# A change to a kernel

A Trainium2 kernel in raw Bass. Each change is traced through the code before it is run; then its result is given, and at the end why.

## The inputs

From the reference program:

~~~python
kernel_name = 'mk_hybrid_d1_jaxref_r8_90fca9'
~~~

The reference program's inputs, by name, type and shape:

~~~text
L0_attn_a_x: float32 [4, 1024, 128]
L0_attn_a_omega_proj_w: float32 [2016, 128]
L0_attn_a_omega_proj_b: float32 [2016]
L0_attn_a_omega_out_w: float32 [128, 64]
L0_attn_a_omega_out_b: float32 [128]
L0_attn_a_vq_proj_in_w: float32 [64, 128]
L0_attn_a_vq_proj_in_b: float32 [64]
L0_attn_a_vq_proj_out_w: float32 [128, 64]
L0_attn_a_vq_proj_out_b: float32 [128]
L0_attn_a_codebook: float32 [32, 64]
L0_attn_a_omega_mix: float32 []
L0_attn_a_vq_mix: float32 []
L0_attn_a_norm_w: float32 [128]
L0_attn_b_Wq: float32 [16, 8, 128]
L0_attn_b_bq: float32 [16, 8]
L0_attn_b_Wk: float32 [16, 8, 128]
L0_attn_b_bk: float32 [16, 8]
L0_attn_b_Wv: float32 [16, 8, 128]
L0_attn_b_bv: float32 [16, 8]
L0_attn_b_Wo: float32 [128, 128]
L0_attn_b_bo: float32 [128]
L0_ffn_router_w: float32 [8, 128]
L0_ffn_w1: float32 [8, 128, 256]
L0_ffn_w2: float32 [8, 256, 128]
~~~

## The kernel

This version passes the check below. Parts that the changes do not touch are left out, as marked.

~~~python
from contextlib import ExitStack
import concourse.bass as bass
from concourse import mybir
ALU = mybir.AluOpType
ACT = mybir.ActivationFunctionType
AX = mybir.AxisListType
F32 = mybir.dt.float32
F32R = mybir.dt.float32r
I32 = mybir.dt.int32
U32 = mybir.dt.uint32
P = 128
B, L, D = 4, 1024, 128
TPB = L // P
BLK = 512
NBLK = B * L // BLK
TPK = BLK // P
LNA = 4
RMA = 2
OD = 64
VD, VC = 64, 32
E, HID = 8, 256
CH = HID // P
H, DH = 16, 8
HG = 4
NG = H // HG
RB = 32
STEPS = 2 * TPB
BSTEPS = NG * STEPS
LN_EPS, RMS_EPS, NORM_EPS = 1e-5, 1e-6, 1e-12
RSQRT_MAGIC = 1597463007.0
OMEGA_HALF = OD * OD // 2
C_ID, C_NMQ, C_NMK, C_IOTA, C_ONE, C_END = 0, 128, 129, 130, 162, 163
def ds(start, n):
    return bass.ds(start, n)
class Chain:
    def __init__(self, eng, sem):
        self.eng, self.sem, self.n, self.base = eng, sem, 0, 0
    def __call__(self, ins):
        self.n += 1
        ins.then_inc(self.sem, 1)
        self.eng.wait_ge(self.sem, self.base + self.n)
    def enter(self, rounds_done, per_round):
        self.base, self.n0 = rounds_done * per_round, self.n
    def leave(self, rounds, per_round):
        assert self.n - self.n0 == per_round, (self.n - self.n0, per_round)
        self.base, self.n = 0, self.n0 + rounds * per_round
FFN_CHAIN = 23
ATT_CHAIN = 44
def hybrid_layer(nc, a, out):
    ctx = ExitStack()
    with ctx:
        def sb(name, shape, dt=F32):
            return ctx.enter_context(nc.sbuf_tensor(name, shape, dt))
        def ps(name, shape, dt=F32):
            return ctx.enter_context(nc.psum_tensor(name, shape, dt))
        def sem(name):
            return ctx.enter_context(nc.semaphore(name))
# ... lines 58 to 64 left out
        Q = sb("Q", [P, NG, L], F32R)
        PB = sb("PB", [P, 2, HG, BLK])
        SC = sb("SC", [P, 4096])
        VH = sb("VH", [P, 2048])
# ... lines 69 to 84 left out
        small = sb("small", [P, 64])
        ones = sb("ones", [P, P])
        wexp = sb("wexp", [P, TPK * E])
        hb = sb("hb", [P, TPK, D])
# ... lines 89 to 92 left out
        relu_b, sq_b = PB[:, 0], PB[:, 1]
        hTa = PB[:].rearrange("p a j n -> p (a j n)")
        w_om = SC[:]
        ob = SC[:, 0:1024].rearrange("p (t c) -> p t c", c=P)
        oT2 = SC[:, 1024:2048]
        MX = SC[:, 2048:2560].rearrange("p (t c) -> p t c", c=P)
        accS = SC[:, 2560:3072]
        qf = SC[:, 3072:4096].rearrange("p (u n) -> p u n", u=2)
        tA = SC[:, 0:1024].rearrange("p (u n) -> p u n", u=2)
        sqA = SC[:, 1024:1536]
        w2f = w2s[:].rearrange("p k d -> p (k d)")
        hbA = w2f.rearrange("p (r t d) -> p r t d", r=LNA, d=D)
# ... lines 105 to 134 left out
        Wouth = vgf[0:OD, 1408:1536]
        Mg = SC[:, 1536:2048].rearrange("p (b d) -> p b d", b=B)
        wpi = vgf[:, 1536:1600]
        wpo = vgf[0:VD, 1600:1728]
        code = vgf[0:VC, 1728:1792]
        coden = vgf[0:VC, 1792:1856]
        bpb = vgf[0:B, 1856:1920]
        crow = SC[:, 2048:2560].rearrange("p (b d) -> p b d", b=B)
        row = lgT[0:1, :].rearrange("p (k d) -> p k d", k=4)
        cbrow = vgf[0:1, 1920:2048]
# ... lines 145 to 154 left out
        sc4 = sb("sc4", [B, VC])
        m84 = sb("m84", [B, 8])
        ix4 = sb("ix4", [B, 8], U32)
        if4 = sb("if4", [B, 1])
        oh = sb("oh", [B, VC])
        ohT = sb("ohT", [VC, B])
        pad = sb("pad", [1, 1])
        bvc = sb("bvc", [P, 1])
        mix = small[:, 0:1]
        vqm = small[:, 1:2]
        six = ps("six", [P, 6, BLK])
        big, s1 = six[:, 0:4], six[:, 4:6]
        se = six[:, 0:2]
        sl = six[:, 0:HG]
        sm = six[:, 2:6].rearrange("p (r a) n -> p r (a n)", a=2)
        acc = ps("acc", [P, BLK])
        misc = ps("misc", [P, BLK])
        S = {n: sem(n) for n in (
            "x0_loaded", "x1_loaded", "x2_loaded", "x3_loaded", "cst_loaded", "w1_loaded", "w2_loaded",
            "wom_loaded", "vq_loaded", "attw_loaded", "wqk_loaded", "ub_loaded", "bu0_loaded", "bu1_loaded",
            "dve_step", "h_ready", "lnt_done", "ht_ready", "hlo_ready",
            "w1_split", "rw_split", "wqk_split", "km_zeroed", "pool_zeroed", "fills_done",
            "hm_ready", "vqp_done", "par_done", "par_taken", "ubt_done", "nn_ready", "om_done", "om_taken",
            "cn_ready", "cnt_done", "cnt_taken", "vsc_done", "oh_ready", "oht_done", "oht_taken", "code_done",
            "vq_ready", "crow_done", "crow_ready", "mg_ready", "cb_ready", "cbr_done", "cbr_taken", "cbb_done",
            "cbb_ready", "a2_done", "a2_sq", "t_ready", "x1_ready",
            "router_done", "lgt_stored", "lg_done", "lg_taken", "d_ready", "ed_ready",
            "hid_done", "relu_done", "sqv_done", "sqa_done", "y_done", "comb_done",
            "s2_done", "s1_done", "pv_done", "exp_done", "max_done", "acc_stored",
            "qkp_done", "qkp_taken", "qk_split", "km_stored", "mx_ready", "mxt_done", "q_shifted",
            "ot_done", "o_normed", "obt_done", "obt_stored", "wo_done", "x_added", "x_biased",
            "v_done", "v_stored", "vg_ready", "out_stored", "mx_zeroed")}
        G_ = S.__getitem__
        x_loaded = [G_(f"x{b}_loaded") for b in range(B)]
        block = ctx.enter_context(nc.Block())
        def ln_count(kind, n):
            return NBLK * kind + n + 1
        def bank_a1(n):
            return misc[:] if n % 2 == 0 else acc[:]
        @block.sync
        def _(sp):
            xv = a["x"].rearrange("b (p i) d -> p b (i d)", p=P)
            for b in range(B):
                sp.dma_start(x[:, b * L:(b + 1) * L], xv[:, b, :]).then_inc(x_loaded[b], 16)
                if b == 0:
                    sp.dma_start(cst[:], a["cst"]).then_inc(G_("cst_loaded"), 16)
            sp.dma_start(w1f.rearrange("p (e h) -> p e h", e=E),
                         a["w1"].rearrange("e d h -> d e h")).then_inc(G_("w1_loaded"), 16)
            sp.dma_start(w_om, a["w_om"]).then_inc(G_("wom_loaded"), 16)
            for dst, src in ((Wout, a["woutT"]), (wpi, a["wpiT"]), (wpo, a["wpoT"]), (code, a["cb"]),
                             (row[0:1, 0, :], a["bpo"]), (row[0:1, 1, :], a["bout"]), (row[0:1, 2, :], a["bo"]),
                             (bpc[:], a["bpi"].rearrange("a n -> n a")), (bpb, a["bpi"].broadcast_to([B, VD])),
                             (mix, a["mix"].broadcast_to([P, 1])), (vqm, a["vqm"].broadcast_to([P, 1])),
                             (nwb[:], a["nw"].broadcast_to([P, D])), (bvc[:], a["bv"].rearrange("a n -> n a"))):
                sp.dma_start(dst, src).then_inc(G_("vq_loaded"), 16)
            for dst, src in ((wqf[:, 0:NG * P], a["wqs"]), (wqf[:, NG * P:2 * NG * P], a["wks"]),
                             (rwf[:], a["rwT"])):
                sp.dma_start(dst, src).then_inc(G_("wqk_loaded"), 16)
            for dst, src in ((wvT[:], a["wvT"]), (woT[:], a["woT"]), (bqk[:, 0:NG], a["bqs"]),
                             (bqk[:, NG:2 * NG], a["bks"])):
                sp.dma_start(dst, src).then_inc(G_("attw_loaded"), 16)
            for hv in range(2):
                if hv == 0:
                    sp.wait_ge(G_("w1_split"), 2)
                else:
                    sp.wait_ge(G_("lnt_done"), NBLK)
                sp.dma_start(par_buf[hv][32:32 + B, :], a["b_om"][:, hv * OMEGA_HALF:(hv + 1) * OMEGA_HALF]
                             .broadcast_to([B, OMEGA_HALF])).then_inc(G_(f"bu{hv}_loaded"), 16)
            for hv in range(2):
                sp.wait_ge(G_("par_taken"), 4 * (hv + 1))
                for b in range(B):
                    sp.dma_start(Ub[hv * 32:(hv + 1) * 32, b, :],
                                 par_buf[hv][b:b + 1, :].rearrange("o (i j) -> o i j", j=OD)
                                 ).then_inc(G_("ub_loaded"), 16)
            sp.wait_ge(G_("ub_loaded"), 32 * B)
            sp.dma_start(w2s[:], a["w2"].rearrange("e (c h) d -> h (e c) d", c=CH)).then_inc(G_("w2_loaded"), 16)
            def spread_keys(done, g):
                for half in range(2):
                    sp.wait_ge(G_("qk_split"), 4 * done + 2 * half + 1)
                    for j in range(HG):
                        sp.dma_start(Km[RB * j:RB * (j + 1), g, j, half * BLK:(half + 1) * BLK].bitcast(F32),
                                     Kst[RB * j:RB * (j + 1), :].bitcast(F32)).then_inc(G_("km_stored"), 16)
            sp.wait_ge(G_("km_zeroed"), 1)
            spread_keys(0, 0)
            spread_keys(1, 1)
            with sp.Fori(0, B - 1) as b:
                for g in range(NG):
                    spread_keys(4 * b + g + 2, (g + 2) % NG)
            spread_keys(4 * (B - 1) + 2, 2)
            spread_keys(4 * (B - 1) + 3, 3)
            ov = out.rearrange("b (p u i) d -> p b u (i d)", p=P, u=2)
            with sp.Fori(0, B) as b:
                for u in range(2):
                    sp.wait_ge(G_("comb_done"), E * (NBLK + 2 * b + u + 1))
                    sp.dma_start(ov[:, ds(b, 1), u, :], x[:, ds(b * L + u * BLK, BLK)]
                                 .rearrange("p (o n) -> p o n", o=1)).then_inc(G_("out_stored"), 16)
            sp.wait_ge(G_("out_stored"), 16 * NBLK)
        @block.gpsimd
        def _(pl):
            pl.memset(ones[:], 1.0).then_inc(G_("fills_done"), 1)
            pl.wait_ge(G_("cst_loaded"), 16)
            pl.wait_ge(G_("w1_loaded"), 16)
            pl.tensor_copy(w1h[:], w1f).then_inc(G_("w1_split"), 1)
            pl.wait_ge(G_("w1_split"), 1)
            pl.tensor_tensor(w1l[:], w1f, w1h[:].bitcast(F32), ALU.subtract).then_inc(G_("w1_split"), 1)
            pl.wait_ge(G_("wqk_loaded"), 48)
            pl.tensor_copy(rwh[:], rwf[:]).then_inc(G_("rw_split"), 1)
            pl.wait_ge(G_("rw_split"), 1)
            pl.tensor_tensor(rwl[:], rwf[:], rwh[:].bitcast(F32), ALU.subtract).then_inc(G_("rw_split"), 1)
            for g in range(NG):
                ins = pl.memset(Km[:, g].bitcast(F32), 0.0)
            ins.then_inc(G_("km_zeroed"), 1)
            def residual_add(n):
                pl.wait_ge(G_("t_ready"), n + 1)
                pl.tensor_tensor(x[:, n * BLK:(n + 1) * BLK], x[:, n * BLK:(n + 1) * BLK], tA[:, n % 2, :],
                                 ALU.add).then_inc(G_("x1_ready"), 1)
            def low_part(kind, n):
                m = NBLK * (kind - 1) + n + 1
                pl.wait_ge(G_("ht_ready"), ln_count(kind, n))
                pl.tensor_tensor(hTl[:, ds((n % 4) * BLK, BLK)], hf_block(n), hTh[:, ds((n % 4) * BLK, BLK)]
                                 .bitcast(F32), ALU.subtract).then_inc(G_("hlo_ready"), 1)
                return m
            def hf_block(n):
                return VH[:, ds(1024 + (n % 2) * BLK, BLK)]
            for n in range(NBLK):
                residual_add(n)
                if n == NBLK - RMA - 1:
                    low_part(1, 0)
            low_part(1, 1)
            wq4 = wqf.rearrange("p (a g c) -> p a g c", a=2, g=NG)
            for s, (hi, lo) in enumerate(((wqh, wql), (wkh, wkl))):
                pl.tensor_copy(hi[:], wq4[:, s]).then_inc(G_("wqk_split"), 1)
                pl.wait_ge(G_("wqk_split"), 2 * s + 1)
                pl.tensor_tensor(lo[:], wq4[:, s], hi[:].bitcast(F32), ALU.subtract).then_inc(G_("wqk_split"), 1)
            pl.wait_ge(G_("wqk_split"), 4)
            pl.memset(Vg[:], 0.0).then_inc(G_("pool_zeroed"), 1)
            pl.memset(MX, 0.0).then_inc(G_("mx_zeroed"), 1)
            pl.wait_ge(G_("pool_zeroed"), 1)
            pl.memset(Vg[:, :, :, :, DH:DH + 1], 1.0).then_inc(G_("pool_zeroed"), 1)
            with pl.Fori(2, NBLK) as n:
                low_part(1, n)
            def bias_block(n):
                pl.wait_ge(G_("h_ready"), ln_count(2, n))
                xb = x[:, ds(n * BLK, BLK)].rearrange("p (t c) -> p t c", c=D)
                pl.tensor_tensor(xb, xb, cbb[:].rearrange("p (o c) -> p o c", o=1).broadcast_to([P, TPK, D]),
                                 ALU.add).then_inc(G_("x_biased"), 1)
            def group_values(g):
                v = Vst.rearrange("p (t h d) -> p t h d", t=TPB, d=DH)[:, :, HG * g:HG * (g + 1), :]
                pl.tensor_tensor(Vg[:, g % 2, :, :, 0:DH], v, one.broadcast_to([P, TPB, HG, DH]), ALU.mult).then_inc(G_("vg_ready"), 1)
            low_part(2, 0)
            low_part(2, 1)
            pl.wait_ge(G_("v_stored"), 2)
            pl.wait_ge(G_("pool_zeroed"), 2)
            group_values(0)
            pl.wait_ge(G_("cbb_ready"), 1)
            bias_block(0)
            bias_block(1)
            def attention_batch(b, last):
                group_values(1)
                if not last:
                    for u in range(2):
                        low_part(2, 2 * b + 2 + u)
                        bias_block(2 * b + 2 + u)
                for g in (2, 3):
                    pl.wait_ge(G_("pv_done"), BSTEPS * b + STEPS * (g - 1))
                    group_values(g)
                if not last:
                    pl.wait_ge(G_("v_stored"), 2 * b + 4)
                    pl.wait_ge(G_("pv_done"), BSTEPS * b + STEPS * 3)
                    group_values(0)
                if not last:
                    pl.wait_ge(G_("pv_done"), BSTEPS * b + BSTEPS)
            with pl.Fori(0, B - 1) as b:
                attention_batch(b, False)
            attention_batch(B - 1, True)
            low_part(3, 0)
            with pl.Fori(1, NBLK) as n:
                low_part(3, n)
        @block.scalar
        def _(act):
            def ht_out(kind, n, guard=None):
                act.wait_ge(G_("lnt_done"), ln_count(kind, n))
                if guard is not None:
                    act.wait_ge(*guard)
                act.activation(VH[:, ds(1024 + (n % 2) * BLK, BLK)], misc[:], ACT.Copy)
                act.activation(hTh[:, ds((n % 4) * BLK, BLK)], misc[:], ACT.Copy).then_inc(G_("ht_ready"), 1)
            for n in range(NBLK):
                act.wait_ge(G_("lnt_done"), ln_count(0, n))
                act.activation(hTa[:, n * BLK:(n + 1) * BLK], bank_a1(n), ACT.Copy,
                               accum_out=hsum[:, n:n + 1]).then_inc(G_("ht_ready"), 1)
            for n in range(NBLK):
                act.wait_ge(G_("a2_done"), n + 1)
                if n:
                    act.wait_ge(G_("a2_sq"), n)
                for i in range(TPK):
                    ins = act.activation(sqA[:, i * D:(i + 1) * D], big[:, n % 4, i * P:(i + 1) * P], ACT.Square,
                                         accum_out=ssq[:, n * TPK + i:n * TPK + i + 1])
                ins.then_inc(G_("a2_sq"), 1)
                if n == NBLK - RMA - 1:
                    act.wait_ge(G_("ub_loaded"), 32 * B)
                    ht_out(1, 0)
            def lo_free(kind, n):
                return G_("hlo_ready"), NBLK * (kind - 1) + n - 1
            def experts_block(f, n, last, beside=None):
                N = NBLK * f + n
                act.wait_ge(G_("router_done"), N + 1)
                act.activation(lgT[:], s1[0:E, 0, :], ACT.Copy).then_inc(G_("lgt_stored"), 1)
                for e in range(E):
                    for c in range(CH):
                        q = CH * e + c
                        act.wait_ge(G_("hid_done"), CH * E * N + q + 1)
                        if c == 0 and not (f == 0 and n_is(n, 0) and e < 2):
                            act.wait_ge(G_("sqv_done"), E * N + e - 1)
                        act.activation(relu_b[:, q % 4, :], big[:, q % 2, :], ACT.Relu
                                       ).then_inc(G_("relu_done"), 1)
                    act.wait_ge(G_("relu_done"), CH * E * N + CH * e + 2)
                    if not (f == 0 and n_is(n, 0) and e < 2):
                        act.wait_ge(G_("y_done"), E * N + e - 1)
                    act.activation(sq_b[:, 2 * (e % 2) + 1, :], relu_b[:, (CH * e + 1) % 4, :], ACT.Square
                                   ).then_inc(G_("sqa_done"), 1)
                    if e == 1:
                        act.wait_ge(G_("d_ready"), N + 1)
                        act.activation(ed[:], dd[:], ACT.Exp).then_inc(G_("ed_ready"), 1)
                    if e == 6 and not last:
                        ht_out(2 * f + 1, n + 1, lo_free(2 * f + 1, n + 1))
                    if beside:
                        beside(e)
            def n_is(n, v):
                return isinstance(n, int) and n == v
            def experts(f):
                experts_block(f, 0, False, attention_end if f else None)
                with act.Fori(1, NBLK - 1) as n:
                    experts_block(f, n, False)
                experts_block(f, NBLK - 1, True, None if f else attention_start)
            def attention_start(e):
                if e == 0:
                    act.wait_ge(G_("attw_loaded"), 64)
                    act.activation(bqs, bqk[:, 0:NG], ACT.Copy, scale=DH ** -0.5).then_inc(G_("cb_ready"), 1)
                    act.wait_ge(G_("cb_ready"), 1)
                elif e in (1, 5):
                    ht_out(2, e // 5)
                elif e in (3, 4, 7):
                    proj_out(0, {3: 0, 4: 1, 7: 2}[e], 0)
            def attention_end(e):
                if e in (2, 3):
                    output_rows(B - 1, e - 2)
            def proj_out(count, task, g):
                act.wait_ge(G_("qkp_done"), count + task + 1)
                if not (isinstance(count, int) and count + task < 1):
                    act.wait_ge(G_("qk_split"), count + task)
                bias = bqs[:, g:g + 1] if task % 2 else bqk[:, NG + g:NG + g + 1]
                scale = DH ** -0.5 if task % 2 else 1.0
                act.activation(qf[:, task % 2, :], misc[:], ACT.Identity, bias=bias, scale=scale)
                act.activation(tr[:], misc[:], ACT.Identity, bias=bias, scale=scale
                               ).then_inc(G_("qkp_taken"), 1)
            def v_out(count, r):
                act.wait_ge(G_("v_done"), count + r + 1)
                act.activation(Vst[:, r * BLK:(r + 1) * BLK], misc[:], ACT.Copy).then_inc(G_("v_stored"), 1)
# ... lines 413 to 419 left out
            def output_rows(b, r):
                act.wait_ge(G_("obt_done"), 2 * b + r + 1)
                act.activation(oT2[:, r * BLK:(r + 1) * BLK], misc[:], ACT.Copy).then_inc(G_("obt_stored"), 1)
            def attention_batch(b, first, last):
                for k in range(BSTEPS):
                    g, kk = divmod(k, STEPS)
                    for j in range(HG):
                        act.wait_ge(G_("s2_done"), HG * (BSTEPS * b + k) + j + 1)
                        if j == 0 and not (first and k < 2):
                            act.wait_ge(G_("pv_done"), BSTEPS * b + k - 1)
                        scores = sl[:, j, :] if last and g == NG - 1 else se[:, j % 2, :]
                        act.activation(PB[:, k % 2, j, :], scores, ACT.Exp).then_inc(G_("exp_done"), 1)
                    if kk in (0, 8) and k > 0:
# ... lines 433 to 443 left out
                    if not last and g in (0, 1) and kk == 14:
                        ht_out(2, 2 * b + 2 + g, (G_("hlo_ready"), NBLK + 2 * b + 1 + g))
                    if last and g == 3 and kk == 9:
                        ht_out(3, 0, (G_("v_done"), 2 * B))
            def acc_out(b, i, first=False):
                act.wait_ge(G_("pv_done"), BSTEPS * b + 8 * (i + 1))
                if not (first and i == 0):
                    act.wait_ge(G_("ot_done"), 8 * b + i)
                act.activation(accS, acc[:], ACT.Copy).then_inc(G_("acc_stored"), 1)
            attention_batch(0, True, False)
            with act.Fori(1, B - 1) as b:
# ... lines 455 to 459 left out
        def _(dve):
            link = Chain(dve, G_("dve_step"))
            def rsqrt(v, y, t):
                yi = y.bitcast(I32)
                link(dve.tensor_scalar(yi, v.bitcast(I32), 1, None, ALU.arith_shift_right))
                link(dve.tensor_scalar(yi, yi, -1.0, RSQRT_MAGIC, ALU.mult, ALU.add))
                for _ in range(3):
                    link(dve.tensor_tensor(t, y, y, ALU.mult))
                    link(dve.scalar_tensor_tensor(out=t, in0=t, scalar=-0.5, in1=v, op0=ALU.mult, op1=ALU.mult))
                    link(dve.scalar_tensor_tensor(out=y, in0=t, scalar=1.5, in1=y, op0=ALU.add, op1=ALU.mult))
            def ln_stats(n, tiles=TPK):
                for i in range(tiles):
                    ins = dve.bn_stats(st[:, i, :], x[:, ds(n * BLK + i * D, D)])
                link(ins)
                dve.memset(pad[:], 0.0)
                for i in range(tiles):
                    ins = dve.bn_aggr(mv[:, i, :], st[:, i, :])
                link(ins)
                link(dve.tensor_scalar(ve[:, 0:tiles], mv[:, 0:tiles, 1], LN_EPS, None, ALU.add))
            def ln_rsqrt(tiles=TPK):
                rsqrt(ve[:, 0:tiles], rs[:, 0:tiles], nt[:, 0:tiles])
            def ln_apply(n, dst, k):
                for i in range(TPK):
                    c = k * TPK + i
                    ins = dve.tensor_scalar(dst[:, i, :], x[:, ds(n * BLK + i * D, D)], mv[:, c, 0:1],
                                            rs[:, c:c + 1], ALU.subtract, ALU.mult)
                ins.then_inc(G_("h_ready"), 1)
            def ln_norm(kind, n):
                if not (kind == 1 and n_is(n, 0)):
                    dve.wait_ge(G_("lnt_done"), ln_count(kind, n) - 1)
                ln_apply(n, hb, 0)
            def layer_norm(kind, n):
                ln_stats(n)
                ln_rsqrt()
                ln_norm(kind, n)
            def n_is(n, v):
                return isinstance(n, int) and n == v
            def over_b(ap):
                return ap.broadcast_to([ap.shape[0], B, D])
            for n in range(0, NBLK, LNA):
                for b in range(n // 2, (n + LNA) // 2):
# ... lines 501 to 524 left out
            def omega_params(c):
                dve.wait_ge(G_(f"bu{c // 4}_loaded"), 16)
                dve.wait_ge(G_("par_done"), c + 1)
                buf, cols = par_buf[c // 4], slice((c % 4) * BLK, (c % 4 + 1) * BLK)
                dve.tensor_tensor(buf[0:B, cols], big[0:B, c % 4, :], buf[32:32 + B, cols], ALU.add
                                  ).then_inc(G_("par_taken"), 1)
            dve.wait_ge(G_("vqp_done"), 1)
# ... lines 532 to 545 left out
            omega_params(5)
            dve.wait_ge(G_("vsc_done"), 1)
            link(dve.tensor_copy(sc4[:], s1[0:B, 1, 64:64 + VC]))
            link(dve.max(m84[:], sc4[:]))
            link(dve.max_index(ix4[:], m84[:], sc4[:]))
            link(dve.tensor_copy(if4[:], ix4[:, 0:1]))
            dve.tensor_scalar(oh[:], iota[0:B, :], if4[:, 0:1], None, ALU.is_equal).then_inc(G_("oh_ready"), 1)
            omega_params(6)
            omega_params(7)
            dve.wait_ge(G_("oht_done"), 1)
            dve.tensor_copy(ohT[:], s1[0:VC, 1, 128:128 + B]).then_inc(G_("oht_taken"), 1)
            dve.wait_ge(G_("code_done"), 1)
            link(dve.tensor_tensor(vqT[:], s1[0:VD, 1, 160:160 + B], vT[:], ALU.subtract))
            dve.tensor_tensor(vqT[:], vqT[:], vT[:], ALU.add).then_inc(G_("vq_ready"), 1)
            link(dve.memset(crow, 0.0))
            dve.wait_ge(G_("crow_done"), 1)
            link(dve.tensor_tensor(crow[0:1], s1[0:1, 0, :].rearrange("p (b d) -> p b d", b=B),
                                   over_b(row[0:1, 0:1, :]), ALU.add))
            dve.scalar_tensor_tensor(out=crow[0:1], in0=crow[0:1], scalar=vqm[0:1, :], in1=over_b(row[0:1, 3:4, :]),
                                     op0=ALU.mult, op1=ALU.add).then_inc(G_("crow_ready"), 1)
            idb = ident.rearrange("p (o d) -> p o d", o=1)
            dve.tensor_copy(Mg[OD:P], over_b(idb[OD:P]))
            dve.wait_ge(G_("ubt_done"), 1)
            dve.tensor_tensor(Nn[:], misc[0:OD, 0:B * OD].rearrange("p (b j) -> p b j", b=B), Ub,
                              ALU.subtract).then_inc(G_("nn_ready"), 1)
            for s in range(3):
                dve.wait_ge(G_("om_done"), s + 1)
                z = acc[0:OD, :].rearrange("p (b d) -> p b d", b=B)
                y = Mg[0:OD]
                if s == 0:
                    dve.scalar_tensor_tensor(out=y, in0=z, scalar=1.0 / 6.0, in1=over_b(Wouth.rearrange(
                        "p (o d) -> p o d", o=1)), op0=ALU.mult, op1=ALU.add).then_inc(G_("om_taken"), 1)
                elif s == 1:
                    dve.tensor_tensor(y, z, over_b(Wout.rearrange("p (o d) -> p o d", o=1)), ALU.add
                                      ).then_inc(G_("om_taken"), 1)
                else:
                    link(dve.tensor_tensor(y, z, over_b(Wout.rearrange("p (o d) -> p o d", o=1)), ALU.add))
            dve.scalar_tensor_tensor(out=Mg[0:OD], in0=Mg[0:OD], scalar=mix[0:OD, :], in1=over_b(idb[0:OD]),
                                     op0=ALU.mult, op1=ALU.add).then_inc(G_("mg_ready"), 1)
            for n in range(0, NBLK, RMA):
                if n == NBLK - 2 * RMA:
                    dve.wait_ge(G_("x1_ready"), 1)
                    layer_norm(1, 0)
                tiles = RMA * TPK
                dve.wait_ge(G_("a2_sq"), n + RMA)
                link(dve.tensor_scalar(ve[:, 0:tiles], ssq[:, n * TPK:n * TPK + tiles], 1.0 / D, RMS_EPS,
                                       ALU.mult, ALU.add))
                ln_rsqrt(tiles)
                for k in range(RMA):
                    if n + k >= 2:
                        dve.wait_ge(G_("x1_ready"), n + k - 1)
                    for i in range(TPK):
                        c = k * TPK + i
                        ins = dve.scalar_tensor_tensor(out=tA[:, k, i * D:(i + 1) * D],
                                                       in0=big[:, (n + k) % 4, i * D:(i + 1) * D],
                                                       scalar=rs[:, c:c + 1], in1=nwb[:], op0=ALU.mult, op1=ALU.mult)
                    ins.then_inc(G_("t_ready"), 1)
            def add_expert(f, n, e):
                N = NBLK * f + n
                dve.wait_ge(G_("y_done"), E * N + e + 1)
                if not (f == 0 and n_is(n, 0) and e == 0):
                    dve.wait_ge(G_("comb_done"), E * N + e)
                for i in range(TPK):
                    xt = x[:, ds(n * BLK + i * D, D)]
                    ins = dve.scalar_tensor_tensor(out=xt, in0=big[:, 2 + e % 2, i * D:(i + 1) * D],
                                                   scalar=wexp[:, i * E + e:i * E + e + 1], in1=xt,
                                                   op0=ALU.mult, op1=ALU.add)
                ins.then_inc(G_("comb_done"), 1)
            def top_two(N):
                dve.wait_ge(G_("lg_done"), N + 1)
                dve.tensor_copy(lg[:], s1[:, 1, 0:TPK * E].rearrange("p (t e) -> p t e", e=E)
                                ).then_inc(G_("lg_taken"), 1)
                dve.wait_ge(G_("lg_taken"), N + 1)
                dve.memset(pad[:], 0.0)
                for i in range(TPK):
                    ins = dve.max(m8[:, i, :], lg[:, i, :])
                link(ins)
                dve.tensor_tensor(dd[:], m8[:, :, 1], m8[:, :, 0], ALU.subtract).then_inc(G_("d_ready"), 1)
                for i in range(TPK):
                    ins = dve.max_index(ix[:, i, :], m8[:, i, :], lg[:, i, :])
                link(ins)
                link(dve.tensor_copy(ixf[:], ix[:, :, 0:2]))
            def expert_weights(N):
                dve.wait_ge(G_("ed_ready"), N + 1)
                link(dve.tensor_scalar(eds[:], ed[:], 1.0, None, ALU.add))
                link(dve.reciprocal(pr[:, 0, :], eds[:]))
                link(dve.tensor_tensor(pr[:, 1, :], ed[:], pr[:, 0, :], ALU.mult))
                io = iota[:, 0:E].rearrange("p (o e) -> p o e", o=1).broadcast_to([P, TPK, E])
                for s, w in enumerate((wa, wb)):
                    ins = dve.tensor_tensor(w[:], io, ixf[:, :, s:s + 1].broadcast_to([P, TPK, E]), ALU.is_equal)
                link(ins)
                for s, w in enumerate((wa, wb)):
                    ins = dve.tensor_tensor(w[:], w[:], pr[:, s, :].rearrange("p (t o) -> p t o", o=1)
                                            .broadcast_to([P, TPK, E]), ALU.mult)
# ... lines 640 to 642 left out
            def experts_block(f, n, last, beside=None):
                N = NBLK * f + n
                for e in range(E):
                    dve.wait_ge(G_("relu_done"), CH * E * N + CH * e + 1)
                    if not (f == 0 and n_is(n, 0) and e < 2):
                        dve.wait_ge(G_("y_done"), E * N + e - 1)
                    rl = relu_b[:, (CH * e) % 4, :]
                    dve.tensor_tensor(sq_b[:, 2 * (e % 2), :], rl, rl, ALU.mult).then_inc(G_("sqv_done"), 1)
                    if e == 0 and not n_is(n, 0):
                        add_expert(f, n - 1, E - 1)
                    if e == 1:
                        top_two(N)
                        expert_weights(N)
                    if e == 2:
                        add_expert(f, n, 0)
                    if e >= 2:
                        add_expert(f, n, e - 1)
                    if not last and e == 3:
                        if f == 0:
                            dve.wait_ge(G_("x1_ready"), NBLK)
                        ln_stats(n + 1)
                    if not last and e == 4:
                        ln_rsqrt()
                    if not last and e == 5:
                        ln_norm(2 * f + 1, n + 1)
                    if beside:
                        beside(e)
            def experts(f):
                experts_block(f, 0, False, attention_end if f else None)
                with dve.Fori(1, NBLK - 1) as n:
                    link.enter(n - 1, FFN_CHAIN)
                    experts_block(f, n, False)
                    link.leave(NBLK - 2, FFN_CHAIN)
                experts_block(f, NBLK - 1, True, None if f else attention_start)
                add_expert(f, NBLK - 1, E - 1)
            def attention_start(e):
# ... lines 679 to 690 left out
            def attention_end(e):
                if e == 0:
                    normalise(B - 1, 7)
                elif e in (3, 4):
                    add_output(B - 1, e - 3)
            def split_out(count, task, g):
                dve.wait_ge(G_("qkp_taken"), count + task + 1)
                u = task // 2
                if task % 2:
                    dst, mask = Q[:, g, u * BLK:(u + 1) * BLK], nmq
                else:
                    dst, mask = Kst[:], nmk
                    if not (isinstance(count, int) and count + task == 0):
                        dve.wait_ge(G_("km_stored"), count * 32 + u * 64)
                dve.scalar_tensor_tensor(out=dst, in0=tr[:].bitcast(F32), scalar=mask, in1=qf[:, task % 2, :],
                                         op0=ALU.mult, op1=ALU.add).then_inc(G_("qk_split"), 1)
            def maxima(count, kk):
                for i in range(2):
                    t, j = kk // 2, 2 * (kk % 2) + i
                    dve.wait_ge(G_("s1_done"), count + 2 * kk + i + 1)
                    dve.reduce_max(mxp[:, t, j:j + 1], sm[:, i, :], AX.X).then_inc(G_("max_done"), 1)
            def minus_max(count, half):
                dve.wait_ge(G_("max_done"), count + STEPS * (half + 1))
                mh = MX.rearrange("p t (j r) -> p t j r", r=RB)
                mq = mxp[:, TPK * half:TPK * (half + 1)]
                link(dve.tensor_scalar(mh[:, :, :, 24].bitcast(F32R), mq, -1.0, None, ALU.mult))
                dve.scalar_tensor_tensor(out=mh[:, :, :, 25], in0=mq, scalar=-1.0, in1=mh[:, :, :, 24],
                                         op0=ALU.mult, op1=ALU.subtract).then_inc(G_("mx_ready"), 1)
            def shift_queries(count, g, half):
                dve.wait_ge(G_("mxt_done"), count + half + 1)
                qh = Q[:, g, half * BLK:(half + 1) * BLK]
                dve.tensor_tensor(qh, misc[:], qh.bitcast(F32), ALU.add).then_inc(G_("q_shifted"), 1)
            def normalise(b, i):
                g, u = i // 2, i % 2
                dve.wait_ge(G_("ot_done"), 8 * b + i + 1)
                o4 = misc[:].rearrange("p (t j r) -> p t j r", t=TPK, r=RB)
                link(dve.reciprocal(rc[:], o4[:, :, :, DH]))
                dst = ob[:, TPK * u:TPK * (u + 1), HG * DH * g:HG * DH * (g + 1)]
                dve.tensor_tensor(dst.rearrange("p t (j d) -> p t j d", d=DH), o4[:, :, :, 0:DH],
                                  rc[:].rearrange("p t (j o) -> p t j o", o=1).broadcast_to([P, TPK, HG, DH]),
                                  ALU.mult).then_inc(G_("o_normed"), 1)
# ... lines 732 to 743 left out
            def add_output(b, r):
                dve.wait_ge(G_("wo_done"), 2 * b + r + 1)
                dve.wait_ge(G_("x_biased"), 2 * b + r + 1)
                xb = x[:, ds(b * L + r * BLK, BLK)]
                dve.tensor_tensor(xb, misc[:], xb, ALU.add).then_inc(G_("x_added"), 1)
# ... lines 749 to 791 left out
        def _(pe):
            def ln_transpose(kind, n):
                pe.wait_ge(G_("h_ready"), ln_count(kind, n))
                for i in range(TPK):
                    ins = pe.transpose(misc[:, i * P:(i + 1) * P], hb[:, i, :], ident)
                ins.then_inc(G_("lnt_done"), 1)
            pe.wait_ge(G_("cst_loaded"), 16)
            for n in range(NBLK):
# ... lines 800 to 805 left out
                if n == LNA - 1:
# ... lines 807 to 811 left out
                    pe.wait_ge(G_("fills_done"), 1)
                    pe.matmul(s1[:, 0, 0:D], ones[0:1, :], cbrow, start=True, stop=True).then_inc(G_("cbb_done"), 1)
            pe.wait_ge(G_("hm_ready"), 1)
            pe.matmul(s1[0:VD, 0, 0:B], wpi, hm[:], start=True, stop=True)
            pe.matmul(s1[0:B, 0, 64:128], hm[:], wpi, start=True, stop=True).then_inc(G_("vqp_done"), 1)
            pe.wait_ge(G_("wom_loaded"), 16)
            def omega_params(c):
                if c >= 4:
                    pe.wait_ge(G_("par_taken"), c - 3)
                pe.matmul(big[0:B, c % 4, :], hm[:], w_om[:, c * BLK:(c + 1) * BLK], start=True, stop=True
                          ).then_inc(G_("par_done"), 1)
            for c in range(4):
                omega_params(c)
            pe.wait_ge(G_("cn_ready"), 1)
            pe.transpose(s1[0:VD, 1, 0:VC], coden, ident[0:VC, 0:VC])
            pe.transpose(s1[0:VD, 1, VC:VC + B], v4n[:], ident[0:B, 0:B]).then_inc(G_("cnt_done"), 1)
            omega_params(4)
            omega_params(5)
            pe.wait_ge(G_("cnt_taken"), 1)
            pe.matmul(s1[0:B, 1, 64:64 + VC], vnT[:], cnT[:], start=True, stop=True).then_inc(G_("vsc_done"), 1)
            omega_params(6)
            omega_params(7)
            pe.wait_ge(G_("oh_ready"), 1)
            pe.transpose(s1[0:VC, 1, 128:128 + B], oh[:], ident[0:B, 0:B]).then_inc(G_("oht_done"), 1)
            pe.wait_ge(G_("oht_taken"), 1)
            pe.matmul(s1[0:VD, 1, 160:160 + B], code, ohT[:], start=True, stop=True).then_inc(G_("code_done"), 1)
            pe.wait_ge(G_("vq_ready"), 1)
            for b in range(B):
                ins = pe.matmul(s1[0:1, 0, b * D:(b + 1) * D], vqT[:, b:b + 1], wpo, start=True, stop=True)
            ins.then_inc(G_("crow_done"), 1)
            pe.wait_ge(G_("ub_loaded"), 32 * B)
            pe.wait_ge(G_("ht_ready"), NBLK)
            for b in range(B):
                ins = pe.transpose(misc[0:OD, b * OD:(b + 1) * OD], Ub[:, b, :], ident[0:OD, 0:OD])
            ins.then_inc(G_("ubt_done"), 1)
            pe.wait_ge(G_("nn_ready"), 1)
            for s in range(3):
                if s:
                    pe.wait_ge(G_("om_taken"), s)
                for b in range(B):
                    ins = pe.matmul(acc[0:OD, b * D:(b + 1) * D], Nn[:, b, :], Wout if s == 0 else Mg[0:OD, b, :],
                                    start=True, stop=True)
                ins.then_inc(G_("om_done"), 1)
            pe.wait_ge(G_("crow_ready"), 1)
            pe.wait_ge(G_("mg_ready"), 1)
            for n in range(NBLK):
                if n >= 4:
                    pe.wait_ge(G_("t_ready"), n - 3)
                for i in range(TPK):
                    T = n * TPK + i
                    pe.matmul(big[:, n % 4, i * D:(i + 1) * D], hTa[:, T * P:(T + 1) * P], Mg[:, n // 2, :],
                              start=True, stop=False)
                    ins = pe.matmul(big[:, n % 4, i * D:(i + 1) * D], ones[:], crow[:, n // 2, :],
                                    start=False, stop=True)
                ins.then_inc(G_("a2_done"), 1)
                if n == NBLK - RMA - 1:
                    ln_transpose(1, 0)
            def n_is(n, v):
                return isinstance(n, int) and n == v
            def three(dst, wh, wl, hoff, width=BLK):
                hh, hl = hTh[:, ds(hoff, width)], hTl[:, ds(hoff, width)]
                pe.matmul(dst, wh, hh, start=True, stop=False)
                pe.matmul(dst, wl, hh, start=False, stop=False)
                return pe.matmul(dst, wh, hl, start=False, stop=True)
            def expert_out(N, e):
                pe.wait_ge(G_("sqv_done"), E * N + e + 1)
                pe.wait_ge(G_("sqa_done"), E * N + e + 1)
                if not (n_is(N, 0) and e < 2):
                    pe.wait_ge(G_("comb_done"), E * N + e - 1)
                for i in range(TPK):
                    for c in range(CH):
                        ins = pe.matmul(big[:, 2 + e % 2, i * D:(i + 1) * D],
                                        sq_b[:, 2 * (e % 2) + c, i * P:(i + 1) * P], w2s[:, CH * e + c, :],
                                        start=(c == 0), stop=(c == CH - 1))
                ins.then_inc(G_("y_done"), 1)
            def experts_block(f, n, last, beside=None):
                N = NBLK * f + n
                hoff = (n % 4) * BLK
                pe.wait_ge(G_("hlo_ready"), 2 * NBLK * f + n + 1)
                three(s1[0:E, 0, :], rwh[:], rwl[:], hoff).then_inc(G_("router_done"), 1)
                for e in range(E):
                    if e == 1:
                        pe.wait_ge(G_("lgt_stored"), N + 1)
                        if not n_is(N, 0):
                            pe.wait_ge(G_("lg_taken"), N)
                    for c in range(CH):
                        q = CH * e + c
                        if not (n_is(N, 0) and q < 2):
                            pe.wait_ge(G_("relu_done"), CH * E * N + q - 1)
                        w = slice(q * P, (q + 1) * P)
                        three(big[:, q % 2, :], w1h[:, w], w1l[:, w], hoff).then_inc(G_("hid_done"), 1)
                    if e == 0 and not n_is(n, 0):
                        expert_out(N - 1, E - 1)
                    if e == 1:
                        for i in range(TPK):
                            ins = pe.transpose(s1[:, 1, i * E:(i + 1) * E], lgT[:, i * P:(i + 1) * P],
                                               ident[0:E, 0:E])
                        ins.then_inc(G_("lg_done"), 1)
                    if e > 0:
                        expert_out(N, e - 1)
                    if e == 6 and not last:
                        pe.wait_ge(G_("ht_ready"), ln_count(2 * f + 1, n))
                        ln_transpose(2 * f + 1, n + 1)
                    if beside:
                        beside(e)
            def experts(f):
                if f == 0:
                    pe.wait_ge(G_("rw_split"), 2)
                    pe.wait_ge(G_("w1_split"), 2)
                    pe.wait_ge(G_("w2_loaded"), 16)
                experts_block(f, 0, False, attention_end if f else None)
                with pe.Fori(1, NBLK - 1) as n:
                    experts_block(f, n, False)
                experts_block(f, NBLK - 1, True, None if f else attention_start)
                expert_out(NBLK * f + NBLK - 1, E - 1)
            def attention_start(e):
                if e == 0:
                    pe.wait_ge(G_("wqk_split"), 4)
                    ln_transpose(2, 0)
                elif e == 2:
                    pe.wait_ge(G_("hlo_ready"), NBLK + 1)
# ... lines 933 to 936 left out
                elif e == 4:
                    pe.wait_ge(G_("qkp_taken"), 2)
                    ln_transpose(2, 1)
                elif e == 6:
                    pe.wait_ge(G_("hlo_ready"), NBLK + 2)
# ... lines 942 to 961 left out
            def project(count, task, g, b):
                wh, wl = ((wkh, wkl), (wqh, wql))[task % 2]
                three(misc[:], wh[:, g, :], wl[:, g, :], (b % 2) * 2 * BLK + (task // 2) * BLK
                      ).then_inc(G_("qkp_done"), 1)
            def values(r):
                for i in range(TPK):
                    ins = pe.matmul(misc[:, i * P:(i + 1) * P], hf[:, r, i * P:(i + 1) * P], wvT[:],
                                    start=True, stop=True)
                ins.then_inc(G_("v_done"), 1)
            def first_pass(count, g, kk, i):
                t, j = kk // 2, 2 * (kk % 2) + i
                if not (isinstance(count, int) and count == 0 and kk == 0):
                    pe.wait_ge(G_("max_done"), count + 2 * kk + i - 1)
                for th in range(2):
                    ins = pe.matmul(sm[:, i, th * BLK:(th + 1) * BLK], Q[:, g, t * P:(t + 1) * P],
                                    Km[:, g, j, th * BLK:(th + 1) * BLK], start=True, stop=True)
                ins.then_inc(G_("s1_done"), 1)
            def turn_maxima(count, half):
                pe.wait_ge(G_("mx_ready"), count + half + 1)
                for i in range(TPK):
                    ins = pe.transpose(misc[:, i * P:(i + 1) * P], MX[:, i, :], ident)
                ins.then_inc(G_("mxt_done"), 1)
            def turn_output(b, i):
                pe.wait_ge(G_("acc_stored"), 8 * b + i + 1)
                for t in range(TPK):
                    ins = pe.transpose(misc[:, t * P:(t + 1) * P], accS[:, t * P:(t + 1) * P], ident)
                ins.then_inc(G_("ot_done"), 1)
            def group_ready(done, g):
                pe.wait_ge(G_("qk_split"), 4 * done + 4)
                pe.wait_ge(G_("km_stored"), 128 * done + 128)
# ... lines 992 to 1012 left out
            def output_transpose(b, r):
                for t in range(TPK):
                    ins = pe.transpose(misc[:, t * P:(t + 1) * P], ob[:, TPK * r + t, :], ident)
                ins.then_inc(G_("obt_done"), 1)
            def output_times_wo(b, r):
                if r == 0:
                    pe.wait_ge(G_("obt_stored"), 2 * b + 2)
                for t in range(TPK):
                    c = (TPK * r + t) * P
                    ins = pe.matmul(misc[:, t * P:(t + 1) * P], oT2[:, c:c + P], woT[:], start=True, stop=True)
                ins.then_inc(G_("wo_done"), 1)
            def attention_batch(b, first, last):
                prev = None if first else (G_("o_normed"), 8 * b - 1)
                for k in range(BSTEPS):
                    g, kk = divmod(k, STEPS)
# ... lines 1028 to 1030 left out
                    def second_pass(j):
                        banks = 2 if more else HG
                        if not (first and k == 0 and j < 2):
                            free = banks if kk or j > 1 else 2
                            pe.wait_ge(G_("exp_done"), HG * (BSTEPS * b + k) + j - free + 1)
                        pe.matmul(sl[:, j % banks, :], Km[:, g, j, t * P:(t + 1) * P],
                                  Q[:, g, u * BLK:(u + 1) * BLK], start=True, stop=True
                                  ).then_inc(G_("s2_done"), 1)
                    if kk == 0:
                        pe.wait_ge(G_("q_shifted"), 2 * Gn + 1)
                        if more:
                            group_ready(Gn + 1, (g + 1) % NG)
                        else:
                            pe.wait_ge(G_("max_done"), 2 * STEPS * NG * B)
                    if kk == 8:
# ... lines 1046 to 1076 left out
                    if last and g == 3 and kk == 8:
                        task = (ln_transpose, (3, 0), "ht_ready", ln_count(3, 0))
                    if kk == 14 and g < 2 and not last:
                        task = (ln_transpose, (2, 2 * b + 2 + g), "ht_ready", ln_count(2, 2 * b + 2 + g))
                    if kk == 12:
                        task = (turn_output, (b, 2 * g), "o_normed", 8 * b + 2 * g + 1)
# ... lines 1083 to 1090 left out
            def times_values(b, k, first=False):
                g, kk = divmod(k, STEPS)
                t = kk % TPB
                pe.wait_ge(G_("exp_done"), HG * (BSTEPS * b + k + 1))
                if kk == 0:
                    pe.wait_ge(G_("vg_ready"), 4 * b + g + 1)
                if t == 0 and not (first and k == 0):
                    pe.wait_ge(G_("acc_stored"), 8 * b + k // 8)
                for j in range(HG):
                    ins = pe.matmul(acc[RB * j:RB * (j + 1), :], Vg[:, g % 2, t, j, :], PB[:, k % 2, j, :],
                                    start=(t == 0), stop=(t == TPB - 1))
                ins.then_inc(G_("pv_done"), 1)
# ... lines 1103 to 1109 left out
def kernel(**inputs):
# ... lines 1111 to 1120 left out
    def stacked(w):
        o = np.zeros((D, NG, HG, RB), np.float32)
        t = w.reshape(NG, HG, DH, D).transpose(3, 0, 1, 2)
        for k in range(3):
            o[:, :, :, k * DH:(k + 1) * DH] = t
        return o.reshape(D, NG * P)
    def stacked_bias(v, one):
        o = np.zeros((NG, HG, RB), np.float32)
        for k in range(3):
            o[:, :, k * DH:(k + 1) * DH] = v.reshape(NG, HG, DH)
        o[:, :, 3 * DH:3 * DH + 2] = one
        return o.reshape(NG, P).T
    cst = np.zeros((P, C_END), np.float32)
    cst[:, :P] = np.eye(P)
# ... lines 1135 to 1154 left out
    for name, v in arrays.items():
        v = np.ascontiguousarray(v)
        feeds[f"in_{name}"] = v
        aps[name] = nc.dram_tensor(f"in_{name}", v.shape, mybir.dt.from_np(v.dtype), kind="ExternalInput").ap()
    res = nc.dram_tensor("out_0", (B, L, D), F32, kind="ExternalOutput").ap()
    hybrid_layer(nc, aps, res)
    done = run_bass_kernel_spmd(nc, [feeds], core_ids=[0])
    return done.results[0]["out_0"]
~~~

## The check

Each version is built for the chip and then run in the instruction-level simulator with its race detector on. The run must end, and the outputs must be finite and agree with the reference within bounds. A version can fail by a data race, a semaphore race, a deadlock, NaN or inf, wrong values, a read of memory that it has not written, or a refusal by the build. The simulator fills memory that was never written with NaN and refuses most reads of bytes that still belong to an earlier tile. The race detector takes semaphore waits and drains, with what follows from them, as order. Queue order serves between TensorE's matmuls and transposes, except in the row-tile case below; on another engine it does not order a compute instruction's write after an earlier compute instruction's read, whatever the distance. It also counts as data races, when nothing orders them, two engines on one PSUM bank and 32-partition quadrant, reads included; two matmuls from different row tiles of one tiling mode into one bank and quadrant; and two Pool instructions in which different Q7 cores both read or both write the same 16 partitions, the cores being counted from each operand's start partition. A wait on an engine's compute instruction covers its earlier compute instructions. Most reads of SBUF or PSUM bytes last written under another tensor's name are refused, padding included.

## Change 1, to the kernel above

~~~diff
--- before.py
+++ after.py
@@ -15,7 +15,7 @@
 NBLK = B * L // BLK
 TPK = BLK // P
 LNA = 4
-RMA = 2
+RMS_GROUPS = ((0, 2), (2, 2), (4, 4))
 OD = 64
 VD, VC = 64, 32
 E, HID = 8, 256
@@ -191,6 +191,8 @@
             return NBLK * kind + n + 1
         def bank_a1(n):
             return misc[:] if n % 2 == 0 else acc[:]
+        def bank_a2(n):
+            return six[:, n, :] if n < 6 else acc[:] if n == 6 else six[:, 3, :]
         @block.sync
         def _(sp):
             xv = a["x"].rearrange("b (p i) d -> p b (i d)", p=P)
@@ -278,7 +280,7 @@
                 return VH[:, ds(1024 + (n % 2) * BLK, BLK)]
             for n in range(NBLK):
                 residual_add(n)
-                if n == NBLK - RMA - 1:
+                if n == RMS_GROUPS[-1][0] - 1:
                     low_part(1, 0)
             low_part(1, 1)
             wq4 = wqf.rearrange("p (a g c) -> p a g c", a=2, g=NG)
@@ -347,12 +349,11 @@
                 if n:
                     act.wait_ge(G_("a2_sq"), n)
                 for i in range(TPK):
-                    ins = act.activation(sqA[:, i * D:(i + 1) * D], big[:, n % 4, i * P:(i + 1) * P], ACT.Square,
+                    ins = act.activation(sqA[:, i * D:(i + 1) * D], bank_a2(n)[:, i * P:(i + 1) * P], ACT.Square,
                                          accum_out=ssq[:, n * TPK + i:n * TPK + i + 1])
                 ins.then_inc(G_("a2_sq"), 1)
-                if n == NBLK - RMA - 1:
-                    act.wait_ge(G_("ub_loaded"), 32 * B)
-                    ht_out(1, 0)
+            act.wait_ge(G_("ub_loaded"), 32 * B)
+            ht_out(1, 0)
             def lo_free(kind, n):
                 return G_("hlo_ready"), NBLK * (kind - 1) + n - 1
             def experts_block(f, n, last, beside=None):
@@ -582,22 +583,22 @@
                     link(dve.tensor_tensor(y, z, over_b(Wout.rearrange("p (o d) -> p o d", o=1)), ALU.add))
             dve.scalar_tensor_tensor(out=Mg[0:OD], in0=Mg[0:OD], scalar=mix[0:OD, :], in1=over_b(idb[0:OD]),
                                      op0=ALU.mult, op1=ALU.add).then_inc(G_("mg_ready"), 1)
-            for n in range(0, NBLK, RMA):
-                if n == NBLK - 2 * RMA:
+            for n, blocks in RMS_GROUPS:
+                if n == RMS_GROUPS[-1][0]:
                     dve.wait_ge(G_("x1_ready"), 1)
                     layer_norm(1, 0)
-                tiles = RMA * TPK
-                dve.wait_ge(G_("a2_sq"), n + RMA)
+                tiles = blocks * TPK
+                dve.wait_ge(G_("a2_sq"), n + blocks)
                 link(dve.tensor_scalar(ve[:, 0:tiles], ssq[:, n * TPK:n * TPK + tiles], 1.0 / D, RMS_EPS,
                                        ALU.mult, ALU.add))
                 ln_rsqrt(tiles)
-                for k in range(RMA):
+                for k in range(blocks):
                     if n + k >= 2:
                         dve.wait_ge(G_("x1_ready"), n + k - 1)
                     for i in range(TPK):
                         c = k * TPK + i
-                        ins = dve.scalar_tensor_tensor(out=tA[:, k, i * D:(i + 1) * D],
-                                                       in0=big[:, (n + k) % 4, i * D:(i + 1) * D],
+                        ins = dve.scalar_tensor_tensor(out=tA[:, k % 2, i * D:(i + 1) * D],
+                                                       in0=bank_a2(n + k)[:, i * D:(i + 1) * D],
                                                        scalar=rs[:, c:c + 1], in1=nwb[:], op0=ALU.mult, op1=ALU.mult)
                     ins.then_inc(G_("t_ready"), 1)
             def add_expert(f, n, e):
@@ -855,17 +856,17 @@
             pe.wait_ge(G_("crow_ready"), 1)
             pe.wait_ge(G_("mg_ready"), 1)
             for n in range(NBLK):
-                if n >= 4:
-                    pe.wait_ge(G_("t_ready"), n - 3)
+                if n == NBLK - 1:
+                    pe.wait_ge(G_("t_ready"), 4)
                 for i in range(TPK):
                     T = n * TPK + i
-                    pe.matmul(big[:, n % 4, i * D:(i + 1) * D], hTa[:, T * P:(T + 1) * P], Mg[:, n // 2, :],
+                    pe.matmul(bank_a2(n)[:, i * D:(i + 1) * D], hTa[:, T * P:(T + 1) * P], Mg[:, n // 2, :],
                               start=True, stop=False)
-                    ins = pe.matmul(big[:, n % 4, i * D:(i + 1) * D], ones[:], crow[:, n // 2, :],
+                    ins = pe.matmul(bank_a2(n)[:, i * D:(i + 1) * D], ones[:], crow[:, n // 2, :],
                                     start=False, stop=True)
                 ins.then_inc(G_("a2_done"), 1)
-                if n == NBLK - RMA - 1:
-                    ln_transpose(1, 0)
+            ln_transpose(1, 0)
+            pe.wait_ge(G_("t_ready"), 5)
             def n_is(n, v):
                 return isinstance(n, int) and n == v
             def three(dst, wh, wl, hoff, width=BLK):
~~~

### Trace

1. The diff, in order.
 - `RMA = 2` becomes `RMS_GROUPS = ((0, 2), (2, 2), (4, 4))`.
 - New `bank_a2(n)`: blocks 0..5 use `six` banks 0..5, block 6 uses `acc`, block 7 uses `six` bank 3.
 - Pool: `low_part(1, 0)` moves from after `residual_add(5)` to after `residual_add(3)`.
 - ACT: squares read `bank_a2(n)`; `ht_out(1, 0)` moves from after block 5 to after block 7.
 - DVE: three groups, the last of 16 tiles; `tA[:, k % 2]`; `in0` from `bank_a2`; `layer_norm(1, 0)` precedes the last group.
 - PE: the `t_ready` waits for n >= 4 shrink to one, `t_ready >= 4` at n = 7; `ln_transpose(1, 0)` moves after the loop; `t_ready >= 5` is added after it.

2. Old contents of the newly used banks. Banks 4 and 5 are `s1[:, 0]` and `s1[:, 1]`. Does an earlier reader still hold them? The last use of bank 4 is the `crow_done` matmul, read by the DVE add into `crow`; the last use of bank 5 is the code matmul, read into `vqT` by DVE. Both precede `crow_ready` in DVE order, and PE waits `pe.wait_ge(G_("crow_ready"), 1)`. A wait on an engine's compute instruction covers its earlier compute instructions. For `acc`, the third `om_done` result is read by a linked DVE add before `mg_ready`, also awaited. Closed.

3. Block 7 in bank 3. PE waits `t_ready >= 4`, the increment on block 3's DVE reads. ACT's square reads of block 3 also need to be finished: DVE waited `a2_sq >= 2 + 2 = 4` before that group. So both readers are covered before the rewrite.

4. Deadlock round the moved pieces, with values.
 - Group (0, 2): `a2_sq >= 2`, then `t_ready` 1, 2 with no `x1_ready` wait.
 - Group (2, 2): `a2_sq >= 4`; block 2 waits `x1_ready >= 1`, block 3 waits 2. Pool's `residual_add(0)` and `(1)` supply them. `t_ready` reaches 4.
 - PE writes block 7; ACT brings `a2_sq` to 8.
 - DVE runs `layer_norm(1, 0)` after `x1_ready >= 1`, raising `h_ready` to 9; PE transposes into `misc`, `lnt_done` 9; ACT's `ht_out(1, 0)` raises `ht_ready` to 9; Pool's `low_part(1, 0)` goes on after `residual_add(3)`.
 - Group (4, 4): block 4 waits `x1_ready >= 3`, block 5 waits 4, both from before `low_part`. Block 6 waits 5, which is `residual_add(4)` after `low_part`. That chain uses `h_ready` 9 from before the group, and the new PE wait on `t_ready >= 5` stands after the transposes. No cycle.

5. `tA` slots. Group starts 0, 2, 4 are even, so `k % 2` equals Pool's `n % 2`. Block m reuses the slot of block m-2, whose residual add is `x1_ready` m-1; DVE waits exactly `n + k - 1`. Closed by that line.

6. `ve`, `rs`, `nt` with 16 tiles. Their declarations are left out. Stage one works in groups of `LNA = 4` blocks with `hbA` of four `r` slots and `ln_apply` indexing `rs` by `k * TPK + i`, which points to 16 columns. As for overwriting `rs` after `ln_apply` reads it: the linked `tensor_scalar` into `ve` is waited for first, and that wait covers the earlier reads. No fault is shown here.

7. ACT reads against DVE reads in one bank. DVE enters a group only when `a2_sq` has reached the end of the group, so ACT has finished with those banks. For the last group that is 8, covering banks 4, 5, `acc` and bank 3. PE writes each bank before ACT sees `a2_done`. `misc` is read by ACT only after `lnt_done`, and its next PE write at `e == 6` waits `ht_ready`. Closed.

8. What PE may write after the loop. First the order that the removed code gave: `low_part(1, 0)` followed `residual_add(5)`, which waits `t_ready >= 6`, so `hlo_ready >= 1` carried blocks 0..5 to PE. Now it follows `residual_add(3)`, so it carries only `t_ready` 4. The added PE wait raises this to 5.
 - The router `three(s1[0:E, 0, :], ...)` writes bank 4, holding block 4. `t_ready >= 5` covers its DVE reads.
 - Hidden matmuls write `big[:, q % 2]`, banks 0 and 1, holding blocks 0 and 1. Covered.
 - `expert_out(0, 0)` writes bank 2 and `expert_out(0, 1)` bank 3. Each waits `sqv_done`, a DVE increment after all eight `t_ready`. Covered.
 - At e == 1 the transposes write `s1[:, 1, i * E:(i + 1) * E]`, which is bank 5, holding block 5. Its DVE reads end at `t_ready` 6. Which wait brings 6 to PE?

9. All PE waits between `t_ready >= 5` and those transposes, with N = 0:
 - `rw_split` 2 and `w1_split` 2: Pool increments long before.
 - `w2_loaded` 16: a DMA issued by SP after `ub_loaded`.
 - `hlo_ready >= 1`: Pool, carrying `t_ready` 4 and ACT's `ht_ready` 9.
 - `lgt_stored >= 1`: ACT after `router_done`.
 - `lg_taken`: skipped by `if not n_is(N, 0)`.
 - `relu_done` 1 and 2 for q = 2, 3: ACT.
 
 Could ACT carry a later DVE step? In block 0 for e < 2, `sqv_done` and `y_done` are skipped; its relus wait `hid_done`, and `d_ready` comes only after e = 1's relus, itself behind `lg_done`. The last DVE fact ACT holds is `h_ready` 9 through `lnt_done`, before group (4, 4) reads anything. `expert_out(0, 0)`, with its `sqv_done` wait, stands after the transposes in the e == 1 branch.

10. So DVE's four `scalar_tensor_tensor` reads of `bank_a2(5)` and PE's four transposes into bank 5 have no ordering path. They share all four quadrants and also bytes: columns 0..31 are block 5's first tile. In time DVE probably finishes first, since its reads directly follow `t_ready` 5 while PE has router and hidden matmuls to run. That affects values, not ordering; between two engines the race detector counts only waits and drains, with what follows from them. The Trainium skill's PSUM page likewise asks for semaphore guarding by bank and quadrant.

11. `acc` with block 6: its next PE writes are in attention, after many waits on `comb_done`, which DVE raises after all `t_ready`. No second fault there.

12. Weighing: no deadlock, operands and slots hold, and blocks 0..4, 6 and 7 are guarded. Block 5 in bank 5 needs `t_ready` 6 at the first `lg_done` transposes and PE holds only 5. That missing edge does not depend on schedule, so the forecast is a data race between the PE transposes and the DVE reads in PSUM.

Verdict before the run: it fails with a data race (chance of passing: 7 in 100).

### Result

The version failed with a data race.

~~~text
PsumBankConflict: PSUM bank conflict (core 0): PE WRITE(six) and the earlier DVE READ(six) both use PSUM bank 5, partitions 0-31, and nothing orders them: the earlier instruction is DVE instruction #261 and engine PE is only synchronized with DVE instructions through #257.
Prior Instruction I-4467 : DVE TensorScalarPtr out=[dt.float32@SC_set+896:[[4096, 128], [1, 128]]] in=[dt.float32@six_set+2944:[[3072, 128], [1, 128]], dt.float32@rs_set+7:[[16, 128], [1, 1]], dt.float32@nwb_set:[[128, 128], [1, 128]]] op0=AluOpType.mult reverse0=False op1=AluOpType.mult reverse1=False apply_transpose=False is_tensor_scalar_addr=False is_scalar_tensor_tensor=True is_tensor_tensor_scan=False negate_second_output=False  update:S[t_ready]++1
Current Instruction I-7797 :  PE Matmult out=[dt.float32@six_set+2560:[[3072, 128], [1, 8]]] in=[dt.float32@cst_set:[[163, 8], [1, 8]], dt.float32@lgT_set:[[512, 8], [1, 128]]] start_tensor_calc=True stop_tensor_calc=True is_transpose=True tile_size=(32, 128) tile_position=(0, 0) 
~~~

## Trying a fix

Steps 8 to 10 found this fault. DVE #261, the read at `six_set+2944` that raises `t_ready` to 6, is block 5's last tile in bank 5. PE, at `six_set+2560`, holds DVE through #257, block 4's last read: `t_ready` 5.

~~~diff
--- before.py
+++ after.py
@@ -867,5 +867,5 @@
                 ins.then_inc(G_("a2_done"), 1)
             ln_transpose(1, 0)
-            pe.wait_ge(G_("t_ready"), 5)
+            pe.wait_ge(G_("t_ready"), 6)
             def n_is(n, v):
                 return isinstance(n, int) and n == v
~~~

With `t_ready` at 6, all reads of banks 4 and 5 precede PE's router and transpose writes. The wait brings no deadlock: block 5 needs `x1_ready` 4, supplied by `residual_add(3)` before `low_part(1, 0)`, and `ln_transpose(1, 0)` stands before the wait. Blocks 6 and 7 remain covered by `sqv_done` before bank 3 is rewritten and long before `acc` is. The small risk is a later alias in a left-out line. Chance of passing: 93 in 100.

The patched version passed the check.

The patched version passed, which confirms that 6 suffices in the simulator; it was not run on a chip. The patch cures the fault and keeps the bank map, the 16-tile group and the earlier `low_part(1, 0)`. It gives up one overlap: the router matmuls, which write only bank 4, and the first hidden matmuls behind them, which write banks 0 and 1, now also wait for block 5's reads. Leaving the first wait at 5 and adding a second one for 6, before the transposes at `e == 1` of the first block, would keep that overlap; that form was not run. The check reported no further fault.

## Why change 1 failed

The rule that decides the case comes from the stated check: two engines on one PSUM bank and quadrant need an order made by waits or drains, even where their columns do not meet. Before the change block 5 sat in `big` bank 1, and `low_part(1, 0)` followed `residual_add(5)`, so `hlo_ready` carried `t_ready` 6 to PE. The Trainium skill's PSUM page makes a real overlap an error with wrong reads on trn2; whether the two ever overlap on a chip is open.

The trace in hindsight. The cause was reached correctly; steps 8 to 10 decided it.

One sentence of step 9 is false, without effect on the verdict: the last DVE fact that ACT holds is not `h_ready` 9 but `t_ready` 5, which PE's added wait hands on through `router_done` and `hid_done`. That is still short of 6.

Step 6 rested on left-out declarations; the message prints `rs_set` with 16 columns, which settles `rs`, and the pass of the patched version bears out that the 16-tile group fits. Step 10 pointed to shared bytes in the first tile, which is true of that tile's read; the pair that the message names shares the bank and partitions but no bytes. The pass also supports steps 2 to 5, 7 and 11 in the simulator.

To carry over. When a buffer rotation is replaced by a new block-to-bank map and a producer step is moved earlier, recompute for each bank which count its next writer has been shown, directly or through another engine's semaphore. A threshold must cover the last block in any bank written before the next wait that carries more.
